# A change to a kernel

A Trainium2 kernel in raw Bass. Each change is traced through the code before it is run; then its result is given, and at the end why.

## The inputs

From the reference program:

~~~python
kernel_name = 'mk_adaln_attn_ffn_d2_seqx_r8_a56a9b'
~~~

The reference program's inputs, by name, type and shape:

~~~text
x: float32 [4, 256, 128]
cond_512: float32 [4, 64]
itok_BxS_0_999: int32 [4, 256]
itok_BxS_0_4: int32 [4, 256]
cond_64: float32 [4, 64]
fside_Bx32_0: float32 [4, 32]
mask_BxS_ik0: int32 [4, 256]
L0_cond_W_dec: float32 [64, 3870]
L0_cond_b_dec: float32 [3870]
L0_cond_V: float32 [30, 128]
L0_attn_Wq: float32 [128, 128]
L0_attn_bq: float32 [128]
L0_attn_Wk: float32 [128, 128]
L0_attn_bk: float32 [128]
L0_attn_Wv: float32 [128, 128]
L0_attn_bv: float32 [128]
L0_attn_Wproj: float32 [16, 128]
L0_attn_log_bandwidth: float32 [16]
L0_cond2_pw_g: float32 [125, 128]
L0_cond2_pw_b: float32 [125, 128]
L0_cond2_cp_g: float32 [5, 128]
L0_cond2_cp_b: float32 [5, 128]
L0_cond2_tm_g: float32 [5, 128]
L0_cond2_tm_b: float32 [5, 128]
L0_cond2_ms_g: float32 [3, 128]
L0_cond2_ms_b: float32 [3, 128]
L0_cond2_mem_W1: float32 [64, 128]
L0_cond2_mem_b1: float32 [128]
L0_cond2_mem_W2: float32 [128, 128]
L0_cond2_mem_b2: float32 [128]
L0_cond2_mem_g: float32 [128]
L0_cond2_mem_be: float32 [128]
L0_cond2_noi_W1: float32 [64, 128]
L0_cond2_noi_b1: float32 [128]
L0_cond2_noi_W2: float32 [128, 128]
L0_cond2_noi_b2: float32 [128]
L0_cond2_noi_g: float32 [128]
L0_cond2_noi_be: float32 [128]
L0_cond2_res_W1: float32 [32, 128]
L0_cond2_res_b1: float32 [128]
L0_cond2_res_W2: float32 [128, 128]
L0_cond2_res_b2: float32 [128]
L0_cond2_res_g: float32 [128]
L0_cond2_res_be: float32 [128]
L0_cond2_int_W1: float32 [768, 128]
L0_cond2_int_b1: float32 [128]
L0_cond2_int_W2: float32 [128, 128]
L0_cond2_int_b2: float32 [128]
L0_cond2_int_g: float32 [128]
L0_cond2_int_be: float32 [128]
L0_cond2_aw: float32 [6]
L0_ffn_W_in: float32 [128, 512]
L0_ffn_b_in: float32 [512]
L0_ffn_W_out: float32 [512, 128]
L0_ffn_b_out: float32 [128]
L1_cond_weight: float32 [128, 128]
L1_cond_bias: float32 [128]
L1_cond_affine_w: float32 [128, 64]
L1_cond_affine_b: float32 [128]
L1_attn_Wq: float32 [128, 128]
L1_attn_bq: float32 [128]
L1_attn_Wk: float32 [128, 128]
L1_attn_bk: float32 [128]
L1_attn_Wv: float32 [128, 128]
L1_attn_bv: float32 [128]
L1_attn_Wp: float32 [128, 128]
L1_attn_bp: float32 [128]
L1_attn_lambda_q1: float32 [8, 1, 8]
L1_attn_lambda_k1: float32 [8, 1, 8]
L1_attn_lambda_q2: float32 [8, 1, 8]
L1_attn_lambda_k2: float32 [8, 1, 8]
L1_cond2_k_aff_w: float32 [128, 64]
L1_cond2_k_aff_b: float32 [128]
L1_cond2_k_w: float32 [128, 128]
L1_cond2_k_b: float32 [128]
L1_cond2_o_aff_w: float32 [128, 64]
L1_cond2_o_aff_b: float32 [128]
L1_cond2_o_w: float32 [128, 128]
L1_cond2_o_b: float32 [128]
L1_ffn_wqkv: float32 [2, 128, 1536]
L1_ffn_q_scale: float32 [2, 64]
L1_ffn_k_scale: float32 [2, 64]
L1_ffn_wo: float32 [2, 512, 128]
L1_ffn_ln_g: float32 [2, 128]
L1_ffn_ln_b: float32 [2, 128]
L1_ffn_w1: float32 [2, 128, 682]
L1_ffn_b1: float32 [2, 682]
L1_ffn_w2: float32 [2, 341, 128]
L1_ffn_b2: float32 [2, 128]
~~~

## The kernel

This version passes the check below. Parts that the changes do not touch are left out, as marked.

~~~python
from contextlib import ExitStack
import numpy as np
import concourse.bass as bass
from concourse import mybir
F32 = mybir.dt.float32
BF16 = mybir.dt.bfloat16
I32 = mybir.dt.int32
ALU = mybir.AluOpType
ACT = mybir.ActivationFunctionType
AX = mybir.AxisListType
P = 128
B, S = 4, 256
TOK = B * S
NT = TOK // P
H = 16
HD = P // H
KDEC = 30
BANK = 512
DEPTH = 2
LH, LD = 8, 64
WIN = 64
FF = 512
HID = P * 4 * 2 // 3
GT = (HID + P - 1) // P
KEYS = P + WIN
# ... lines 26 to 28 left out
PACKS = [
# ... lines 30 to 34 left out
    + [(f"{s}_W1", P) for s, _ in STATES] + [(f"{s}_W2", P) for s, _ in STATES]
    + [("st_b1", 3), ("st_b2", 3), ("st_g", 3), ("st_be", 3)]
    + [("pw", 2 * P), ("cp", 2 * P), ("tm", 2 * P), ("ms", 2 * P), ("iota", 1)]
    + [("int_W1", 6 * P), ("int_W2", P), ("int_b1", 1), ("int_b2", 1), ("int_g", 1), ("int_be", 1)]
    + [("win_T", FF), ("b_in", FF // P), ("wout", FF), ("b_out", 1)],
    [(f"m{n}_{k}", c) for n in "cko" for k, c in (("wT", P), ("affT", P), ("affb", 1), ("b", 1))]
    + [("aq", P), ("ak", P), ("aqb", 1), ("akb", 1), ("av", P), ("avb", P), ("ap", P), ("apb", 1),
# ... lines 42 to 48 stand in the diff
    at, widths = {}, []
    for n, entries in enumerate(PACKS):
        c = 0
        for name, width in entries:
# ... lines 53 to 58 left out
def build_program(nc, packs, ids, tri, z_dram, qk_dram, out):
    ctx = ExitStack()
    with ctx:
# ... lines 62 to 74 left out
        def sem(name):
            name = place[name][0] if name in place else name
            if name not in sems:
                sems[name] = ctx.enter_context(nc.semaphore(name))
            return sems[name]
        def prepared(step):
            return sem(step), place[step][1]
        def sb(name, shape, dt=F32):
            return ctx.enter_context(nc.sbuf_tensor(name, shape, dt))
        arena = sb("arena", [P, ARENA])
        def at(first, count, rows=P):
            return arena[0:rows, first:first + count]
        wt = [at(12 * TOK, WIDTHS[0])] + [sb(f"pack{n}_sb", [P, WIDTHS[n]]) for n in range(1, len(PACKS))]
        def w(name, layer=None, rows=P):
            if layer is not None:
                n = LAYER0 + layer
            else:
                n = next(n for n in range(len(PACKS)) if (n, name) in COLS)
            c, width = COLS[n, name]
            return wt[n][0:rows, c:c + width]
        ps = ctx.enter_context(nc.psum_tensor("ps", [P, 8 * BANK], F32))
        def banks(first, count=2):
            return ps[:, first * BANK:(first + count) * BANK]
        halves = [slice(0, BANK), slice(BANK, TOK)]
# ... lines 99 to 101 left out
        x2T = sb("x2T", [P, TOK])
        x3T = sb("x3T", [P, TOK])
        fT = x1T
        idt = w("ident")
# ... lines 106 to 111 left out
        def small(n, rows=P):
            used[0] += n
            return sm[0:rows, used[0] - n:used[0]]
        def rep(ap, shape):
            return ap.to_broadcast(shape)
        mm = nc.tensor.matmul
        links = [0]
        def chained(dve):
            def link(ins):
                links[0] += 1
                ins.then_inc(sem("dve_chain"), 1)
                dve.wait_ge(sem("dve_chain"), links[0])
# ... lines 124 to 145 left out
        def dve_decode(dve):
            dve.wait_ge(sem("load0"), 16)
            dve.wait_ge(sem("u_product"), 1)
            dve.tensor_tensor(uT.rearrange("p (b k) -> p b k", b=B),
                              banks(0, 1)[:, 0:B * KDEC].rearrange("p (k b) -> p b k", b=B),
                              rep(w("bdec").unsqueeze(1), [P, B, KDEC]), ALU.add).then_inc(sem("u_ready"), 1)
            dve.tensor_scalar(u_last, banks(1, 1)[0:KDEC, 0:B], w("bdec_last", rows=KDEC), None,
                              ALU.add).then_inc(sem("u_ready"), 1)
        def act_decode(act):
            act.wait_ge(sem("u_ready"), 2)
            for b in range(B):
                act.wait_ge(sem("t_product"), b // 2 * 2 + 2)
                act.activation(tT[:, bat[b]], banks(2)[0:KDEC, bat[b]], ACT.Identity,
                               bias=u_last[:, b:b + 1]).then_inc(sem("t_ready"), 1)
            for n in range(2):
                act.wait_ge(sem("h_product"), n + 1)
                act.activation(hT[:, halves[n]], banks(4)[:, halves[n]], ACT.Copy).then_inc(sem("h_ready"), 1)
# ... lines 163 to 248 left out
        def act_bump_main(act, before):
            for n in range(2):
                act.wait_ge(sem("q_product"), n + 1)
                act.activation(qT[:, halves[n]], banks(0)[:, halves[n]], ACT.Identity,
                               bias=w("bq")).then_inc(sem("q_ready"), 1)
            before()
            act.wait_ge(sem("zk_ready"), 2)
            for h in range(H):
# ... lines 257 to 261 left out
                for b, jt in CHUNKS[:BY_ACT]:
                    act.activation(bump[h % 2][:, (2 * b + jt) * S:(2 * b + jt + 1) * S],
                                   zq_of(h, b), ACT.Abs,
                                   bias=zk_neg[:, (2 * b + jt) * H + h:(2 * b + jt) * H + h + 1]
# ... lines 266 to 286 left out
            dve.wait_ge(sem("v_product"), NT)
# ... lines 288 to 352 left out
        TABLES = [("pw", 125), ("tm", 5), ("ms", 3), ("cp", 5)]
# ... lines 354 to 442 left out
        def pe_adaln(pe):
            def gather(i):
                name, rows = TABLES[i]
# ... lines 446 to 465 left out
            for i, (wi, src, ready) in enumerate(parts):
                if ready:
                    pe.wait_ge(sem(ready), 1)
                for n in range(2):
                    last = mm(banks(0)[:, halves[n]], wi, src[:, halves[n]], start=(i == 0), stop=(i == 3),
                              skip_group_check=True)
# ... lines 472 to 479 left out
        def act_adaln(act):
# ... lines 481 to 484 left out
            for b in range(B):
                act.activation(zmid[:, bat[b]], banks(0)[:, bat[b]], ACT.Silu,
                               bias=int_bias[:, b:b + 1]).then_inc(sem("int_act"), 1)
            for n in range(2):
                act.wait_ge(sem("int_product2"), n + 1)
                act.activation(z2[:, halves[n]], banks(2)[:, halves[n]], ACT.Identity,
                               bias=w("int_b2")).then_inc(sem("z2_ready"), 1)
# ... lines 492 to 562 left out
        def dve_spread_max(dve, n):
# ... lines 564 to 567 left out
            top, scale, inv = (q_scale[n][:, i:i + 1] for i in range(3))
# ... lines 569 to 591 left out
        def act_quant_ffn(act):
            act.wait_ge(sem("gelu_scale"), 1)
            for f in range(NF):
                act.wait_ge(sem("hidden_product"), f + 1)
                act.activation(hidden[f], banks(2 * (f % 2)), ACT.Gelu, bias=w("b_in")[:, f:f + 1],
                               scale=gelu_scale[:, f:f + 1]).then_inc(sem("hidden_ready"), 1)
# ... lines 598 to 634 left out
        def act_modulation(act):
            act.wait_ge(*prepared("demod_product"))
            for i in range(3):
                act.activation(demod_ln[i], banks(6, 1)[:, 16 + i * B:16 + (i + 1) * B], ACT.Ln,
                               bias=eps_mod).then_inc(sem("demod_ln"), 1)
# ... lines 640 to 686 left out
                pool.memset(l_probs[n][:, :], 0.0).then_inc(sem("cleared"), 1)
        def pool_clear_stacks(pool):
            pool.wait_ge(*prepared("x1_ready"))
            pool.memset(v9, 1.0).then_inc(sem("cleared"), 1)
            pool.memset(max_wide, 0.0).then_inc(sem("cleared"), 1)
            pool.wait_ge(sem("ln_centred"), 6)
            pool.memset(q_st, 0.0).then_inc(sem("cleared"), 1)
            pool.memset(k_st, 0.0).then_inc(sem("cleared"), 1)
        UNITS = [(b, g) for b in range(B) for g in range(4)]
        PAIRS = [(b, g, pair) for b, g in UNITS for pair in range(2)]
        def stacked(st, h, first, count):
            return st[:, h * TOK + first:h * TOK + first + count]
        def pe_diff(pe):
# ... lines 700 to 722 left out
                last.then_inc(sem("scores"), 1)
# ... lines 724 to 727 left out
            def scores(u):
                b, g, pair = PAIRS[u]
                if u >= 2:
                    pe.wait_ge(sem("probs_ready"), u - 1)
                for x in range(2):
                    h = 4 * g + 2 * pair + x
                    bank = banks(2 * (u % 2) + x, 1)
                    for kt in range(2):
                        mm(bank[:, kt * S:(kt + 1) * S], stacked(k_st, h, b * S + kt * P, P), stacked(q_st, h, b * S, S),
                           start=(kt == 0), stop=False, skip_group_check=True)
                    last = mm(bank.rearrange("p (k q) -> p k q", k=2), rep(sel_bf[:, h:h + 1], [96, P]),
                              rep(z_parts[:, bat[b]].unsqueeze(1), [96, 2, S]), start=False, stop=True,
                              skip_group_check=True)
                last.then_inc(sem("scores_T"), 1)
            def values(n):
                b, g = UNITS[n]
                pe.wait_ge(sem("probs_ready"), 2 * n + 2)
                if n >= 2:
                    pe.wait_ge(sem("o_raw_ready"), n - 1)
                for kt in range(2):
                    for r in range(4):
                        last = mm(ps[32 * r:32 * r + HD + 1, (4 + n % 2) * BANK:(4 + n % 2) * BANK + S],
                                  v9v[:, 2 * b + kt, 4 * g + r, :],
                                  probs[(2 * n + r // 2) % 4][:, (2 * (r % 2) + kt) * S:(2 * (r % 2) + kt + 1) * S],
                                  start=(kt == 0), stop=(kt == 1))
                last.then_inc(sem("probs_used"), 1)
            def turn(b):
                pe.wait_ge(sem("o_raw_ready"), 4 * b + 4)
                if b:
                    pe.wait_ge(sem("o_tok_ready"), b)
                for it in range(2):
                    for g in range(4):
                        last = nc.tensor.transpose(banks(6)[:, (4 * it + g) * P:(4 * it + g + 1) * P],
                                                   o_raw[b % 2][:, g * S + it * P:g * S + (it + 1) * P], idt)
                last.then_inc(sem("o_turned"), 1)
# ... lines 763 to 780 left out
        def act_diff(act):
# ... lines 782 to 794 left out
            for n in range(2):
                act.activation(catT[:, halves[n]], banks(0)[:, halves[n]], ACT.Copy).then_inc(sem("catT_ready"), 1)
        def sync_stack(sp):
# ... lines 798 to 801 left out
            sp.wait_ge(sem("cleared"), 6)
            for half in range(2):
                for i, (st, parts) in enumerate(((q_st, Q_PARTS), (k_st, K_PARTS))):
                    src = qk_dram[i].rearrange("(h d) (n t) -> n d h t", d=HD, n=3)
                    for row, part in enumerate(parts):
                        sp.dma_start(st[row * HD:(row + 1) * HD].rearrange("p (h t) -> p h t", h=H)[:, :, halves[half]],
                                     src[part][:, :, halves[half]]).then_inc(sem(f"stacked{half}"), 16)
        def act_lambda(act):
            act.wait_ge(*prepared("lam_sum"))
            act.activation(lam_p[:, 0:16], lam_s, ACT.Exp).then_inc(sem("lam_exp"), 1)
# ... lines 812 to 828 left out
        def diff_output(dve, link, b):
# ... lines 830 to 833 left out
            dve.tensor_tensor(o_tok[:, bat[b]].rearrange("p (h c) -> p h c", c=HD), acc[:, :, 0:HD],
                              rep(rd.unsqueeze(2), [P, 2 * H, HD]), ALU.mult).then_inc(sem("o_tok_ready"), 1)
        def dve_diff(dve):
# ... lines 837 to 852 left out
            dve.wait_ge(sem("cleared"), 6)
            dve.tensor_tensor(v9v[:, :, :, 0:HD], banks(4).rearrange("p (t h c) -> p t h c", t=NT, h=H),
                              rep(w("avb").rearrange("p (h c) -> p h c", h=H).unsqueeze(1), [P, NT, H, HD]),
                              ALU.add).then_inc(sem("av_ready"), 1)
            nm = neg_max.rearrange("p (t h) -> p h t", t=NT)
            for u, (b, g) in enumerate(UNITS):
                dve.wait_ge(sem("scores"), u + 1)
                dve.tensor_reduce(nm[:, 4 * g:4 * g + 4, 2 * b:2 * b + 2],
                                  banks(4 * (u % 2), 4).rearrange("p (r q k) -> p r q k", r=4, q=2),
                                  AX.X, ALU.max, negate=True).then_inc(sem("neg_max"), 1)
# ... lines 863 to 871 left out
            for n, (b, g) in enumerate(UNITS):
# ... lines 873 to 875 left out
                dve.tensor_copy(o_raw[b % 2][:, g * S:(g + 1) * S],
                                ps[:, (4 + n % 2) * BANK:(4 + n % 2) * BANK + S]).then_inc(sem("o_raw_ready"), 1)
# ... lines 878 to 882 left out
            dve.scalar_tensor_tensor(ov[:, :, 0, :], ov[:, :, 1, :], lam_v[:, 1:2], ov[:, :, 0, :], ALU.mult,
                                     ALU.add).then_inc(sem("cat_ready"), 1)
            dve.wait_ge(sem("diff_product"), 2)
            dve.scalar_tensor_tensor(x3T[:], banks(2), w("apb"), x2T[:], ALU.add, ALU.add).then_inc(sem("x3_ready"), 1)
# ... lines 887 to 912 left out
        def act_token(act):
            act.wait_ge(sem("kx_T"), 1)
            src = banks(2).rearrange("p (t h c) -> p t h c", t=NT, h=H)
            act.activation(kxv[:, :, 0:H, :], src, ACT.Copy).then_inc(sem("kx_ready"), 1)
            act.activation(kxv[:, :, H:HX, :], src[:, :, 0:H - 1, :], ACT.Copy).then_inc(sem("kx_ready"), 1)
            act.wait_ge(sem("g_scores"), HALF + 1)
            for d in range(HALF + 1, H):
                act.activation(g_sv[:, :, 0:H - d, d], g_sv[:, :, d:H, H - d], ACT.Copy).then_inc(sem("g_mirror"), 1)
                act.activation(g_sv[:, :, H - d:H, d], g_sv[:, :, 0:d, H - d], ACT.Copy).then_inc(sem("g_mirror"), 1)
            act.wait_ge(*prepared("g_shifted"))
            act.activation(g_e, g_s, ACT.Exp, scale=HD ** -0.5).then_inc(sem("g_exp"), 1)
            act.wait_ge(sem("g_av_used"), H)
            act.activation(g_oT, banks(4), ACT.Copy).then_inc(sem("g_oT_ready"), 1)
        def pool_token(pool):
            pool.wait_ge(sem("kx_ready"), 2)
            for d in range(HALF + 1):
                if d >= 2:
# ... lines 930 to 935 stand in the diff
        def token_values(eng, d, name):
            if d >= 4:
                eng.wait_ge(sem("g_av_used"), d - 3)
            eng.tensor_tensor(g_av[d % 4].rearrange("p (t h c) -> p t h c", t=NT, h=H), kxv[:, :, d:d + H, :],
                              rep(g_e.rearrange("p (t h d) -> p t h d", t=NT, h=H)[:, :, :, d].unsqueeze(3), [P, NT, H, HD]),
                              ALU.mult).then_inc(sem(name), 1)
        def dve_token(dve):
# ... lines 943 to 945 left out
            for d in range(HALF + 1):
                dve.wait_ge(sem("g_product"), d + 1)
                dve.tensor_reduce(g_sv[:, :, :, d], g_prod[d % 2].rearrange("p (t h c) -> p t h c", t=NT, h=H), AX.X,
                                  ALU.add).then_inc(sem("g_scores"), 1)
            dve.wait_ge(sem("g_mirror"), 2 * (HALF - 1))
            dve.wait_ge(sem("g_scores"), HALF + 1)
# ... lines 952 to 954 left out
            dve.tensor_tensor(s3, s3, rep(g_m.unsqueeze(2), [P, NT * H, H]), ALU.subtract).then_inc(sem("g_shifted"), 1)
            dve.wait_ge(sem("g_exp"), 1)
            link(dve.tensor_reduce(g_m, e3, AX.X, ALU.add))
            link(dve.reciprocal(g_den, g_m))
            dve.tensor_tensor(e3, e3, rep(g_den.unsqueeze(2), [P, NT * H, H]), ALU.mult).then_inc(sem("g_weights"), 1)
            dve.wait_ge(*prepared("g_weights"))
            for d in range(H):
                if d % 3 != 2:
                    token_values(dve, d, "g_av_dve")
# ... lines 964 to 985 stand in the diff
            pool.wait_ge(sem("load7"), 16)
            for l in range(DEPTH):
                pool.wait_ge(sem(f"load{LAYER0 + l}"), 16)
                for i, (table, scale) in enumerate((("cosq", "qs"), ("sinq", "qsr"), ("cosk", "ks"), ("sink", "ksr"))):
                    pool.tensor_scalar(rope[l][:, i * S:(i + 1) * S], w(table), w(scale, l), None,
                                       ALU.mult).then_inc(sem("rope_ready"), 1)
        def shifted(ap):
            v = ap[64:P].rearrange("p (b s) -> p b s", b=B)
            return v[:, :, 0:1], v[:, :, 1:S], v[:, :, 0:S - 1]
        def dve_shift(dve, dst, src, name):
            first, rest, _ = shifted(dst)
            _, _, before = shifted(src)
            dve.memset(first, 0.0)
            dve.tensor_copy(dst[0:64], src[0:64])
            dve.tensor_copy(rest, before).then_inc(sem(name), 1)
        def pe_local(pe, l):
            lu, l8 = l * NU, 8 * l
            pe.wait_ge(sem(f"load{LAYER0 + l}"), 16)
# ... lines 1004 to 1054 stand in the diff
                    pe.wait_ge(sem("l_probs_ready"), lu + u - 1)
# ... lines 1056 to 1112 stand in the diff
            last.then_inc(sem("wo_product"), 1)
            pe.wait_ge(sem("h2s_ready"), l + 1)
            pe_norm(pe, 3 + l, h2s)
            pe.wait_ge(sem("h2n_ready"), 2 * l + 2)
            gt = GT * l
            for i in range(GT):
# ... lines 1119 to 1131 left out
            for i in range(GT):
                pe.wait_ge(sem("gated_ready"), gt + max(i, 1) + 1)
                for n in range(2):
                    last = mm(banks(4)[:, halves[n]], w("w2", l)[:, tile[i]], gated[i][:, halves[n]], start=(i == 0),
                              stop=(i == GT - 1), skip_group_check=True)
            last.then_inc(sem("w2_product"), 1)
        def act_local(act, l):
# ... lines 1139 to 1175 stand in the diff
                if i == 2:
                    act.wait_ge(sem("gated_ready"), GT * l + 1)
                act.activation(gate[i % 2], banks(4 * (i % 2) + 2), ACT.Gelu,
                               bias=w("b1", l)[:, GT + i:GT + i + 1]).then_inc(sem("gate_ready"), 1)
        def pool_local(pool, l):
# ... lines 1181 to 1187 stand in the diff
            src = fT
            if l == 0:
                dve.wait_ge(*prepared("f_ready"))
            else:
# ... lines 1192 to 1252 stand in the diff
            dve_shift(dve, h2s, fmid, "h2s_ready")
            dve_norm(dve, 3 + l, h2s, h2n, "h2_normed")
            for n in range(2):
                dve.wait_ge(sem("h2_normed"), 2 * l + n + 1)
                dve.tensor_scalar(h2n[:, halves[n]], h2n[:, halves[n]], w("lng", l), w("lnb", l), ALU.mult,
                                  ALU.add).then_inc(sem("h2n_ready"), 1)
            for i in range(GT):
                dve.wait_ge(sem("gate_ready"), GT * l + i + 1)
# ... lines 1261 to 1263 left out
            dve.scalar_tensor_tensor(fT[:], banks(4), w("b2", l), fmid, ALU.add, ALU.add).then_inc(sem("f_out"), 1)
            if l == DEPTH - 1:
                dve.wait_ge(sem("f_out"), DEPTH)
                dve.tensor_tensor(x3T[:], x3T[:], fT[:], ALU.add).then_inc(sem("out_ready"), 1)
# ... lines 1268 to 1287 left out
        def _(sp):
# ... lines 1289 to 1301 left out
        def _(pool):
# ... lines 1303 to 1311 left out
        def _(pe):
# ... lines 1313 to 1322 left out
        def _(act):
# ... lines 1324 to 1333 left out
        def _(dve):
# ... lines 1335 to 1343 left out
def tables():
    half = np.arange(0, LD, 2, dtype=np.float32)
# ... lines 1346 to 1350 left out
    scale = np.concatenate([base[None, :].astype(np.float64) ** power[:, None]] * 2, axis=1)
# ... lines 1352 to 1354 left out
    return {k: np.tile(v.T, (2, 1)).astype(np.float32) for k, v in got.items()}
def kernel(**inputs):
# ... lines 1357 to 1361 left out
    def row(v):
        return np.tile(v.reshape(1, -1), (P, 1))
# ... lines 1364 to 1376 left out
    wproj = np.tile(a["L0_attn_Wproj"].reshape(H, H, HD).transpose(2, 1, 0).reshape(HD, H * H), (H, 1))
    logbw = np.zeros((P, 1 + H), np.float32)
    logbw[:, 1:] = a["L0_attn_log_bandwidth"]
    sel = np.zeros((96, H), np.float32)
    for part in range(3):
        logbw[32 * part:32 * part + H, 0] = a["L0_attn_log_bandwidth"]
# ... lines 1383 to 1388 stand in the diff
        "bdec_last": col(bdec[P]), "x": a["x"].reshape(TOK, P).T, "vdec": a["L0_cond_V"],
        "wq": a["L0_attn_Wq"].T, "wk": a["L0_attn_Wk"].T, "wv": a["L0_attn_Wv"].T,
        "bq": col(a["L0_attn_bq"]), "bk": col(a["L0_attn_bk"]), "bv": row(a["L0_attn_bv"]),
        "wproj": wproj, "same_head": np.repeat(np.eye(H, dtype=np.float32), HD, axis=0), "logbw": logbw, "sel": sel,
        "ident": np.eye(P, dtype=np.float32), "mean": np.full((P, P), 1.0 / P, np.float32), "small": small,
        "ones_row": np.ones((1, P), np.float32),
        "cond64": a["cond_64"].T, "fside": a["fside_Bx32_0"].T, "aw": row(cond2["aw"]),
        "iota": col(np.arange(P, dtype=np.float32)),
        "int_W1": by_tile(cond2["int_W1"]), "int_W2": cond2["int_W2"],
        "win_T": by_tile(a["L0_ffn_W_in"].T), "b_in": by_tile(col(a["L0_ffn_b_in"])),
        "wout": by_tile(a["L0_ffn_W_out"]), "b_out": col(a["L0_ffn_b_out"]),
        "aq": a["L1_attn_Wq"].T, "ak": a["L1_attn_Wk"].T, "aqb": col(a["L1_attn_bq"]), "akb": col(a["L1_attn_bk"]),
        "av": a["L1_attn_Wv"].T, "avb": row(a["L1_attn_bv"]), "ap": a["L1_attn_Wp"].T, "apb": col(a["L1_attn_bp"]),
# ... lines 1402 to 1408 stand in the diff
        for k, src, turn in (("wT", "w", 1), ("affT", "aff_w", 1), ("affb", "aff_b", 0), ("b", "b", 0)):
            v = a[f"L1_cond2_{m}_{src}"]
            named[f"m{m}_{k}"] = v.T if turn else col(v)
    for k in ("b1", "b2", "g", "be"):
        named[f"st_{k}"] = np.stack([cond2[f"{s}_{k}"] for s, _ in STATES], axis=1)
        named[f"int_{k}"] = col(cond2[f"int_{k}"])
    for s, _ in STATES:
# ... lines 1416 to 1419 left out
    for l in range(DEPTH):
        f = {k[len("L1_ffn_"):]: v[l] for k, v in a.items() if k.startswith("L1_ffn_")}
        layers.append({
# ... lines 1423 to 1425 left out
            "qs": np.tile(col(f["q_scale"]), (2, 1)), "ks": np.tile(col(f["k_scale"]), (2, 1)),
            "qsr": np.tile(col(f["q_scale"]), (2, 1)), "ksr": np.tile(col(f["k_scale"]), (2, 1)),
# ... lines 1428 to 1451 left out
~~~

## The check

Each version is built for the chip and then run in the instruction-level simulator with its race detector on. The run must end, and the outputs must be finite and agree with the reference within bounds. A version can fail by a data race, a semaphore race, a deadlock, NaN or inf, wrong values, a read of memory that it has not written, or a refusal by the build. The simulator fills memory that was never written with NaN and refuses most reads of bytes that still belong to an earlier tile.

## Change 1, to the kernel above

~~~diff
--- before.py
+++ after.py
@@ -42,7 +42,7 @@
        ("lam", 4 * 64)],
 ] + [[("qkv", 12 * P), ("qrot", 4 * P), ("krot", 4 * P), ("wo", 4 * P), ("w1", 2 * GT * P), ("b1", 2 * GT),
       ("w2", GT * P), ("b2", 1), ("qs", 1), ("ks", 1), ("qsr", 1), ("ksr", 1), ("lng", 1), ("lnb", 1)]
-     ] * DEPTH + [[("cosq", S), ("sinq", S), ("cosk", S), ("sink", S), ("pair", 2)]]
+     ] * DEPTH + [[("cosq", S), ("sinq", S), ("cosk", S), ("sink", S), ("pair", 32)]]
 ROPE = len(PACKS) - 1
 LAYER0 = ROPE - DEPTH
 def pack_columns():
@@ -930,6 +930,7 @@
                     pool.wait_ge(sem("g_scores"), d - 1)
                 pool.tensor_tensor(g_prod[d % 2].rearrange("p (t h c) -> p t h c", t=NT, h=H), kxv[:, :, 0:H, :],
                                    kxv[:, :, d:d + H, :], ALU.mult).then_inc(sem("g_product"), 1)
+            pool_clear_queries(pool)
             pool.wait_ge(*prepared("g_weights"))
             for d in range(2, H, 3):
                 token_values(pool, d, "g_av_pool")
@@ -964,22 +965,22 @@
             dve.wait_ge(sem("o_product"), 1)
             dve_modulated(dve, 2, 0, fT, "f_ready")
         hs = at(0, TOK)
-        qkT = [at((1 + j) * TOK, TOK) for j in range(8)]
-        l_sq = [at(17 * TOK, TOK), at(18 * TOK, TOK)]
-        l_rot = [at(19 * TOK, TOK), at(20 * TOK, TOK)]
-        v_l = at(9 * TOK, NT * FF)
-        lo_tok = at(13 * TOK, NT * FF)
-        loT = [qkT[j] for j in range(4)]
-        l_probs = [sb(f"l_probs{i}", [P, 4 * 2 * P]) for i in range(2)]
-        l_probsT = [at(21 * TOK, TOK), at(22 * TOK, TOK)]
-        ss, rn, rq8 = small(NT * H), small(NT * H), small(NT * LH)
-        l_nmax, l_bias, l_den, l_rden = ([small(4), small(4)] for _ in range(4))
+        k_l = [at((1 + j) * TOK, TOK) for j in range(4)]
+        v_l = at(5 * TOK, NT * FF)
+        q_l = [at(i * TOK, TOK) for i in (13, 14, 15, 16, 17, 18, 20, 21)]
+        l_sq = [at(i * TOK, TOK) for i in (9, 10, 19, 8)]
+        l_rot = [at(11 * TOK, TOK), at(12 * TOK, TOK)]
+        norm_q, norm_k = at(22 * TOK, TOK), at(9 * TOK, TOK)
+        loT = [at((9 + j) * TOK, TOK) for j in range(4)]
+        l_probs = [sb(f"l_probs{i}", [P, 4 * 2 * P]) for i in range(2)] + [x2T]
+        l_probsT = [at(19 * TOK, TOK), at(22 * TOK, TOK)]
+        rq8 = small(NT * LH)
+        l_nmax, l_bias, l_den, l_rden = ([small(4) for _ in range(3)] for _ in range(4))
+        LOG_SCALE = 20
         rope = [sb("rope", [P, 4 * S]), wt[ROPE][:, 0:4 * S]]
-        gated = [at((13 + i) * TOK, TOK) for i in range(GT)]
-        gate = [at(16 * TOK, TOK), at(17 * TOK, TOK)]
-        h2s = at(3 * TOK, TOK)
-        h2n = at(4 * TOK, TOK)
-        fmid = at(5 * TOK, TOK)
+        h2s, h2n, fmid = at(3 * TOK, TOK), at(4 * TOK, TOK), at(5 * TOK, TOK)
+        gated = [at((6 + i) * TOK, TOK) for i in range(GT)]
+        gate = [at(9 * TOK, TOK), at(10 * TOK, TOK)]
         LUNITS = [(t, hg) for t in range(NT) for hg in range(2)]
         NU = len(LUNITS)
         def pool_rope(pool):
@@ -1004,51 +1005,68 @@
             pe.wait_ge(sem("load7"), 16)
             pe.wait_ge(sem("hs_ready"), l + 1)
             qkv = w("qkv", l)
-            def norms(j):
-                pe.wait_ge(sem("l_square"), l8 + j + 1)
-                for t in range(NT):
-                    last = mm(banks(6, 1)[:, t * H + 2 * j:t * H + 2 * j + 2], l_sq[j % 2][:, tile[t]], w("pair"),
-                              start=True, stop=True)
+            def norms(n):
+                pe.wait_ge(sem("l_square"), l8 + 4 * n + 4)
+                if l + n:
+                    pe.wait_ge(sem("ss_ready"), 2 * l + n)
+                for half in range(2):
+                    for j in range(4):
+                        last = mm(ps[32 * j:32 * j + 32, (6 + half) * BANK:(7 + half) * BANK], w("pair"),
+                                  l_sq[j][:, halves[half]], start=True, stop=True)
                 last.then_inc(sem("l_norms"), 1)
+            def v_product(t):
+                if t == 0:
+                    pe.wait_ge(sem("l_square"), l8 + 8)
+                if t >= 4:
+                    pe.wait_ge(sem("v_l_ready"), NT * l + t - 3)
+                mm(banks(t % 4, 1), hs[:, tile[t]], qkv[:, 8 * P:12 * P], start=True,
+                   stop=True).then_inc(sem("v_l_product"), 1)
             for j in range(8):
                 if l8 + j >= 2:
                     pe.wait_ge(sem("l_square"), l8 + j - 1)
-                    pe.wait_ge(sem("l_cos"), l8 + j - 1)
                 for n in range(2):
                     last = mm(banks(2 * (j % 2))[:, halves[n]], qkv[:, j * P:(j + 1) * P], hs[:, halves[n]],
                               start=True, stop=True)
                 last.then_inc(sem("l_plain"), 1)
                 if l8 + j >= 1:
                     pe.wait_ge(sem("l_sin"), l8 + j)
+                if l and j == 0:
+                    pe.wait_ge(sem("f_out"), l)
                 rot = w("qrot" if j < 4 else "krot", l)[:, (j % 4) * P:(j % 4 + 1) * P]
                 for n in range(2):
                     last = mm(banks(4)[:, halves[n]], rot, hs[:, halves[n]], start=True, stop=True)
                 last.then_inc(sem("l_rotated"), 1)
-                if j:
-                    norms(j - 1)
-            norms(7)
-            for t in range(NT):
-                if t >= 2 or t == 1:
-                    if t >= 2:
-                        pe.wait_ge(sem("v_l_ready"), NT * l + t - 1)
-                    if t == 1:
-                        pe.wait_ge(sem("l_cos"), l8 + 8)
-                        pe.wait_ge(sem("l_square"), l8 + 8)
-                mm(banks(7 if t % 2 == 0 else 0, 1), hs[:, tile[t]], qkv[:, 8 * P:12 * P],
-                   start=True, stop=True).then_inc(sem("v_l_product"), 1)
-            pe.wait_ge(sem("rn_ready"), l + 1)
+                if j == 4:
+                    norms(0)
+            v_product(0)
+            v_product(1)
+            norms(1)
+            for t in range(2, NT):
+                v_product(t)
+            pe.wait_ge(sem("rn_ready"), 2 * l + 1)
+            pe.wait_ge(sem("l_sin"), l8 + 8)
             for j in range(4):
-                pe.wait_ge(sem("l_sin"), l8 + 8)
-                if j >= 1:
-                    pe.wait_ge(sem("k_normed"), 4 * l + max(j - 1, 1))
-                for t in range(NT):
+                if j == 1:
+                    pe.wait_ge(sem("ss_ready"), 2 * l + 2)
+                if j == 2:
+                    pe.wait_ge(sem("rn_ready"), 2 * l + 2)
+                    for t in range(NT):
+                        last = nc.tensor.transpose(banks(0)[:, tile[t]], norm_q[:, tile[t]], idt)
+                    last.then_inc(sem("norm_turned"), 1)
+                if j >= 2:
+                    pe.wait_ge(sem("k_normed"), 4 * l + j - 1)
+                for n in range(2):
                     for x in range(2):
-                        c = t * H + LH + 2 * j + x
-                        last = mm(banks(2 + 2 * (j % 2))[x * LD:(x + 1) * LD, tile[t]], rep(rn[:, c:c + 1], [P, LD]),
-                                  idt, start=True, stop=True)
+                        last = mm(banks(4 + 2 * (j % 2))[x * LD:(x + 1) * LD, halves[n]],
+                                  rep(idt[:, 32 * j + x:32 * j + x + 1], [P, LD]), norm_k[:, halves[n]],
+                                  start=True, stop=True)
                 last.then_inc(sem("k_norm_spread"), 1)
+                if j == 0:
+                    pe.wait_ge(sem("v_l_ready"), NT * (l + 1))
             pe.wait_ge(sem("k_normed"), 4 * l + 4)
-            pe.wait_ge(sem("v_l_ready"), NT * (l + 1))
+            pe.wait_ge(sem("rq_ready"), l + 1)
+            pe.wait_ge(sem("q_placed"), 8 * (l + 1))
+            pe.wait_ge(sem("cleared"), 15)
             def scores(u):
                 t, hg = LUNITS[u]
                 if u >= 2:
@@ -1056,57 +1074,50 @@
                 n = KEYS if t % 2 else P
                 k0 = (t + 1) * P - n
                 for i in range(4):
-                    j, half = 2 * hg + i // 2, i % 2
-                    o = (2 * (u % 2) + half) * BANK + (i // 2) * KEYS
-                    mm(ps[:, o:o + n], qkT[j][64 * half:64 * half + 64, tile[t]],
-                       qkT[4 + j][64 * half:64 * half + 64, k0:k0 + n], start=True, stop=False,
-                       tile_position=(64 * half, 0), skip_group_check=True)
+                    h = 4 * hg + i
+                    o = (2 * (u % 2) + i % 2) * BANK + (i // 2) * KEYS
+                    mm(ps[:, o:o + n], q_l[h][:, tile[t]], k_l[h // 2][:, k0:k0 + n], start=True, stop=False,
+                       skip_group_check=True)
                     last = mm(ps[:, o:o + n], ident_bf[:], tri_sb[:, KEYS - n:KEYS], start=False, stop=True,
                               skip_group_check=True)
                 last.then_inc(sem("l_scores"), 1)
             def turn(u):
-                pe.wait_ge(sem("l_probs_ready"), lu + u + 1)
+                t, hg = LUNITS[u]
+                pe.wait_ge(sem("l_scaled"), lu + u + 1)
                 if lu + u >= 1:
-                    pe.wait_ge(sem("l_probsT_ready"), 2 * (lu + u))
+                    pe.wait_ge(sem("l_turn_act"), lu + u)
+                    pe.wait_ge(sem("l_turn_dve"), lu + u)
                 for i in range(4):
-                    for c in range(2):
+                    for c in range(1 - t % 2, 2):
                         last = nc.tensor.transpose(banks(4)[:, (2 * i + c) * P:(2 * i + c + 1) * P],
-                                                   l_probs[u % 2][:, (2 * i + c) * P:(2 * i + c + 1) * P], idt)
+                                                   l_probs[u % 3][:, (2 * i + c) * P:(2 * i + c + 1) * P], idt)
                 last.then_inc(sem("l_turned"), 1)
             def values(u):
                 t, hg = LUNITS[u]
-                pe.wait_ge(sem("l_probsT_ready"), 2 * (lu + u) + 2)
+                pe.wait_ge(sem("l_turn_act"), lu + u + 1)
+                pe.wait_ge(sem("l_turn_dve"), lu + u + 1)
                 if lu + u >= 2:
                     pe.wait_ge(sem("lo_ready"), lu + u - 1)
-                for i in range(4):
-                    o = (6 + u % 2) * BANK + i * LD
-                    h = 4 * hg + i
-                    pt = l_probsT[u % 2]
-                    if t % 2:
-                        mm(ps[:, o:o + LD], pt[:, 2 * i * P:(2 * i + 1) * P],
-                           v_l[:, (t - 1) * FF + h * LD:(t - 1) * FF + (h + 1) * LD], start=True, stop=False)
-                    last = mm(ps[:, o:o + LD], pt[:, (2 * i + 1) * P:(2 * i + 2) * P],
-                              v_l[:, t * FF + h * LD:t * FF + (h + 1) * LD], start=(t % 2 == 0), stop=True)
+                for pair in range(2):
+                    for c in range(1 - t % 2, 2):
+                        for x in range(2):
+                            i = 2 * pair + x
+                            v0 = (t - 1 + c) * FF + (4 * hg + i) * LD
+                            last = mm(ps[x * LD:(x + 1) * LD, (6 + u % 2) * BANK + pair * P:(6 + u % 2) * BANK + (pair + 1) * P],
+                                      v_l[:, v0:v0 + LD], l_probsT[u % 2][:, (2 * i + c) * P:(2 * i + c + 1) * P],
+                                      start=(c == 1 - t % 2), stop=(c == 1), skip_group_check=True)
                 last.then_inc(sem("l_values"), 1)
             scores(0)
-            for u in range(NU):
-                if u + 1 < NU:
-                    scores(u + 1)
-                turn(u)
-                if u:
-                    values(u - 1)
-            values(NU - 1)
+            scores(1)
+            for u in range(2, NU + 3):
+                if u < NU:
+                    scores(u)
+                if u < NU + 2:
+                    turn(u - 2)
+                if u >= 3:
+                    values(u - 3)
+            pe.wait_ge(sem("lo_ready"), lu + NU)
             for j in range(4):
-                if j == 0:
-                    pe.wait_ge(sem("lo_ready"), lu + NU)
-                if j >= 2:
-                    pe.wait_ge(sem("loT_ready"), 4 * l + j - 1)
-                for t in range(NT):
-                    last = nc.tensor.transpose(banks(2 * (j % 2))[:, tile[t]],
-                                               lo_tok[:, t * FF + j * P:t * FF + (j + 1) * P], idt)
-                last.then_inc(sem("lo_T"), 1)
-            for j in range(4):
-                pe.wait_ge(sem("loT_ready"), 4 * l + j + 1)
                 for n in range(2):
                     last = mm(banks(4)[:, halves[n]], w("wo", l)[:, tile[j]], loT[j][:, halves[n]], start=(j == 0),
                               stop=(j == 3), skip_group_check=True)
@@ -1139,37 +1150,56 @@
             lu, l8 = l * NU, 8 * l
             for j in range(8):
                 act.wait_ge(sem("l_cos"), l8 + j + 1)
-                if l8 + j >= 2:
-                    act.wait_ge(sem("l_norms"), l8 + j - 1)
-                act.activation(l_sq[j % 2], banks(2 * (j % 2)), ACT.Square).then_inc(sem("l_square"), 1)
-            for t in range(NT):
+                if l8 + j >= 4:
+                    act.wait_ge(sem("l_norms"), 2 * l + (j // 4))
+                act.activation(l_sq[j % 4], banks(2 * (j % 2)), ACT.Square).then_inc(sem("l_square"), 1)
+                if 1 <= j <= 4:
+                    act.wait_ge(sem("l_roped"), l8 + j)
+                    if j == 1:
+                        act.wait_ge(sem("cleared"), 15)
+                    for x in range(2):
+                        rows = slice(x * LD, (x + 1) * LD)
+                        act.activation(q_l[2 * (j - 1) + x][rows], k_l[j - 1][rows], ACT.Copy).then_inc(sem("q_placed"), 1)
+            for t in range(4):
                 act.wait_ge(sem("v_l_product"), NT * l + t + 1)
-                act.activation(v_l[:, t * FF:(t + 1) * FF], banks(7 if t % 2 == 0 else 0, 1),
-                               ACT.Copy).then_inc(sem("v_l_ready"), 1)
-            act.wait_ge(sem("ss_ready"), l + 1)
-            act.activation(rn, ss, ACT.Sqrt).then_inc(sem("norm_root"), 1)
+                act.activation(v_l[:, t * FF:(t + 1) * FF], banks(t % 4, 1), ACT.Copy).then_inc(sem("v_l_ready"), 1)
+            for n in (1, 0):
+                act.wait_ge(sem("ss_ready"), 2 * l + n + 1)
+                act.activation((norm_q, norm_k)[n], (norm_q, norm_k)[n], ACT.Ln,
+                               scale=2.0 ** LOG_SCALE).then_inc(sem("norm_log"), 1)
+            for i, n in enumerate((1, 0)):
+                act.wait_ge(sem("norm_log"), 2 * l + i + 1)
+                act.activation((norm_q, norm_k)[n], (norm_q, norm_k)[n], ACT.Exp, scale=-0.5,
+                               bias=w("small")[:, 4:5]).then_inc(sem("rn_ready"), 1)
+            for t in range(4, NT):
+                act.wait_ge(sem("v_l_product"), NT * l + t + 1)
+                act.activation(v_l[:, t * FF:(t + 1) * FF], banks(t % 4, 1), ACT.Copy).then_inc(sem("v_l_ready"), 1)
+            def turned(u):
+                act.wait_ge(sem("l_turned"), lu + u + 1)
+                if lu + u >= 2:
+                    act.wait_ge(sem("l_values"), lu + u - 1)
+                half, c = slice(0, BANK), 1 - LUNITS[u][0] % 2
+                act.activation(l_probsT[u % 2][:, half].rearrange("p (i c) -> p i c", i=2)[:, :, c * P:],
+                               banks(4, 1).rearrange("p (i c) -> p i c", i=2)[:, :, c * P:],
+                               ACT.Copy).then_inc(sem("l_turn_act"), 1)
             for u, (t, hg) in enumerate(LUNITS):
                 n = KEYS if t % 2 else P
                 act.wait_ge(sem("l_bias_ready"), lu + u + 1)
-                act.wait_ge(sem("cleared"), 2)
-                if lu + u >= 2:
-                    act.wait_ge(sem("l_turned"), lu + u - 1)
-                    act.wait_ge(sem("lo_ready"), lu + u - 1)
-                if u < 2:
-                    pass
+                act.wait_ge(sem("cleared"), 15)
+                if lu + u >= 3:
+                    act.wait_ge(sem("l_turned"), lu + u - 2)
+                    act.wait_ge(sem("l_rden_ready"), lu + u - 2)
                 for i in range(4):
                     o = (2 * (u % 2) + i % 2) * BANK + (i // 2) * KEYS
                     h = 4 * hg + i
-                    last = act.activation(l_probs[u % 2][:, (2 * i + 2) * P - n:(2 * i + 2) * P], ps[:, o:o + n], ACT.Exp,
-                                          bias=l_bias[u % 2][:, i:i + 1], scale=rq8[:, t * LH + h:t * LH + h + 1],
-                                          accum_out=l_den[u % 2][:, i:i + 1])
+                    last = act.activation(l_probs[u % 3][:, (2 * i + 2) * P - n:(2 * i + 2) * P], ps[:, o:o + n], ACT.Exp,
+                                          bias=l_bias[u % 3][:, i:i + 1], scale=rq8[:, t * LH + h:t * LH + h + 1],
+                                          accum_out=l_den[u % 3][:, i:i + 1])
                 last.then_inc(sem("l_probs_ready"), 1)
-                act.wait_ge(sem("l_turned"), lu + u + 1)
-                act.activation(l_probsT[u % 2][:, 0:BANK], banks(4, 1), ACT.Copy).then_inc(sem("l_probsT_ready"), 1)
-            for j in range(1, 4, 2):
-                act.wait_ge(sem("lo_T"), 4 * l + j + 1)
-                act.wait_ge(sem("loT_ready"), 4 * l + j)
-                act.activation(loT[j], banks(2 * (j % 2)), ACT.Copy).then_inc(sem("loT_ready"), 1)
+                if u >= 2:
+                    turned(u - 2)
+            turned(NU - 2)
+            turned(NU - 1)
             act_norm(act, 3 + l)
             for i in range(GT):
                 act.wait_ge(sem("w1_product"), GT * l + i + 1)
@@ -1181,7 +1211,16 @@
             for j in range(8):
                 pool.wait_ge(sem("l_sin"), 8 * l + j + 1)
                 pool.wait_ge(sem("l_cos"), 8 * l + j + 1)
-                pool.tensor_tensor(qkT[j], qkT[j], l_rot[j % 2], ALU.add).then_inc(sem("l_roped"), 1)
+                pool.tensor_tensor(k_l[j % 4], k_l[j % 4], l_rot[j % 2], ALU.add).then_inc(sem("l_roped"), 1)
+            for u, (t, hg) in enumerate(LUNITS):
+                pool.wait_ge(sem("l_rden_ready"), l * NU + u + 1)
+                n = KEYS if t % 2 else P
+                v = l_probs[u % 3].rearrange("p (i c) -> p i c", i=4)[:, :, 2 * P - n:]
+                pool.tensor_tensor(v, v, rep(l_rden[u % 3].unsqueeze(2), [P, 4, n]), ALU.mult).then_inc(sem("l_scaled"), 1)
+        def pool_clear_queries(pool):
+            for h in range(LH):
+                pool.memset(q_l[h], 0.0).then_inc(sem("cleared"), 1)
+            pool.memset(x2T[:], 0.0).then_inc(sem("cleared"), 1)
         def dve_local(dve, l):
             link = chained(dve)
             lu, l8 = l * NU, 8 * l
@@ -1192,61 +1231,75 @@
                 dve.wait_ge(sem("f_out"), 1)
             dve_shift(dve, hs, src, "hs_ready")
             dve.wait_ge(sem("rope_ready"), 4 * l + 4)
+            def sum_squares(n):
+                dve.wait_ge(sem("l_norms"), 2 * l + n + 1)
+                dve.tensor_scalar((norm_q, norm_k)[n], banks(6), 1e-24, None, ALU.max).then_inc(sem("ss_ready"), 1)
             for j in range(8):
                 cos, sin = (rep(rope[l][:, i * S:(i + 1) * S].unsqueeze(1), [P, B, S]) for i in ((0, 1) if j < 4 else (2, 3)))
                 dve.wait_ge(sem("l_plain"), l8 + j + 1)
-                dve.tensor_tensor(qkT[j].rearrange("p (b s) -> p b s", b=B),
+                if j >= 4:
+                    dve.wait_ge(sem("q_placed"), 8 * l + 2 * (j - 3))
+                dve.tensor_tensor(k_l[j % 4].rearrange("p (b s) -> p b s", b=B),
                                   banks(2 * (j % 2)).rearrange("p (b s) -> p b s", b=B), cos, ALU.mult).then_inc(sem("l_cos"), 1)
                 dve.wait_ge(sem("l_rotated"), l8 + j + 1)
                 if l8 + j >= 2:
                     dve.wait_ge(sem("l_roped"), l8 + j - 1)
                 dve.tensor_tensor(l_rot[j % 2].rearrange("p (b s) -> p b s", b=B),
                                   banks(4).rearrange("p (b s) -> p b s", b=B), sin, ALU.mult).then_inc(sem("l_sin"), 1)
-            dve.wait_ge(sem("l_norms"), l8 + 8)
-            dve.tensor_scalar(ss, banks(6, 1)[:, 0:NT * H], 1e-24, None, ALU.max).then_inc(sem("ss_ready"), 1)
-            dve.wait_ge(sem("norm_root"), l + 1)
-            dve.reciprocal(rn, rn).then_inc(sem("rn_ready"), 1)
-            dve.wait_ge(sem("rn_ready"), l + 1)
-            link(dve.tensor_scalar(rq8.rearrange("p (t h) -> p t h", t=NT), rn.rearrange("p (t h) -> p t h", t=NT)[:, :, 0:LH],
-                                   8.0, None, ALU.mult))
-            dve.wait_ge(sem("l_roped"), l8 + 8)
+                if j == 5:
+                    sum_squares(0)
+            sum_squares(1)
             for j in range(4):
+                dve.wait_ge(sem("l_roped"), l8 + j + 5)
                 dve.wait_ge(sem("k_norm_spread"), 4 * l + j + 1)
-                dve.tensor_tensor(qkT[4 + j], qkT[4 + j], banks(2 + 2 * (j % 2)), ALU.mult).then_inc(sem("k_normed"), 1)
+                dve.tensor_tensor(k_l[j], k_l[j], banks(4 + 2 * (j % 2)), ALU.mult).then_inc(sem("k_normed"), 1)
+                if j == 1:
+                    dve.wait_ge(sem("norm_turned"), l + 1)
+                    dve.tensor_scalar(rq8.rearrange("p (t j x) -> p t j x", t=NT, j=4),
+                                      banks(0).rearrange("p (t j c) -> p t j c", t=NT, j=4)[:, :, :, 0:2], 8.0, None,
+                                      ALU.mult).then_inc(sem("rq_ready"), 1)
+            dve.wait_ge(sem("rq_ready"), l + 1)
             def shift_max(u):
                 t, hg = LUNITS[u]
                 n = KEYS if t % 2 else P
                 dve.wait_ge(sem("l_scores"), lu + u + 1)
                 sv = banks(2 * (u % 2), 2).rearrange("p (x c) -> p x c", x=2)[:, :, 0:2 * KEYS].rearrange(
                     "p x (y k) -> p x y k", y=2)[:, :, :, 0:n]
+                if lu + u >= 3:
+                    dve.wait_ge(sem("l_probs_ready"), lu + u - 2)
+                nmax = l_nmax[u % 3]
+                link(dve.tensor_reduce(nmax.rearrange("p (y x) -> p x y", x=2), sv, AX.X, ALU.max, negate=True))
+                dve.tensor_tensor(l_bias[u % 3], nmax, rq8[:, t * LH + 4 * hg:t * LH + 4 * hg + 4],
+                                  ALU.mult).then_inc(sem("l_bias_ready"), 1)
+            def over_sum(u):
+                dve.wait_ge(sem("l_probs_ready"), lu + u + 1)
+                if lu + u >= 3:
+                    dve.wait_ge(sem("l_scaled"), lu + u - 2)
+                dve.reciprocal(l_rden[u % 3], l_den[u % 3]).then_inc(sem("l_rden_ready"), 1)
+            def turned(u):
+                dve.wait_ge(sem("l_turned"), lu + u + 1)
                 if lu + u >= 2:
-                    dve.wait_ge(sem("l_probs_ready"), lu + u - 1)
-                nmax = l_nmax[u % 2]
-                link(dve.tensor_reduce(nmax.rearrange("p (y x) -> p x y", x=2), sv, AX.X, ALU.max, negate=True))
-                dve.tensor_tensor(l_bias[u % 2], nmax, rq8[:, t * LH + 4 * hg:t * LH + 4 * hg + 4],
-                                  ALU.mult).then_inc(sem("l_bias_ready"), 1)
+                    dve.wait_ge(sem("l_values"), lu + u - 1)
+                half, c = slice(BANK, TOK), 1 - LUNITS[u][0] % 2
+                dve.tensor_copy(l_probsT[u % 2][:, half].rearrange("p (i c) -> p i c", i=2)[:, :, c * P:],
+                                banks(5, 1).rearrange("p (i c) -> p i c", i=2)[:, :, c * P:]).then_inc(sem("l_turn_dve"), 1)
             def output(u):
                 t, hg = LUNITS[u]
-                link(dve.reciprocal(l_rden[u % 2], l_den[u % 2]))
                 dve.wait_ge(sem("l_values"), lu + u + 1)
-                o = lo_tok[:, t * FF + 4 * hg * LD:t * FF + (4 * hg + 4) * LD]
-                dve.tensor_tensor(o.rearrange("p (h c) -> p h c", h=4),
-                                  ps[:, (6 + u % 2) * BANK:(6 + u % 2) * BANK + 4 * LD].rearrange("p (h c) -> p h c", h=4),
-                                  rep(l_rden[u % 2].unsqueeze(2), [P, 4, LD]), ALU.mult).then_inc(sem("lo_ready"), 1)
+                for pair in range(2):
+                    last = dve.tensor_copy(loT[2 * hg + pair][:, tile[t]],
+                                           ps[:, (6 + u % 2) * BANK + pair * P:(6 + u % 2) * BANK + (pair + 1) * P])
+                last.then_inc(sem("lo_ready"), 1)
             shift_max(0)
-            for u in range(NU):
+            for u in range(NU + 3):
                 if u + 1 < NU:
                     shift_max(u + 1)
-                dve.wait_ge(sem("l_turned"), lu + u + 1)
-                dve.tensor_copy(l_probsT[u % 2][:, BANK:TOK], banks(5, 1)).then_inc(sem("l_probsT_ready"), 1)
-                if u:
-                    output(u - 1)
-            output(NU - 1)
-            for j in range(0, 4, 2):
-                dve.wait_ge(sem("lo_T"), 4 * l + j + 1)
-                if j:
-                    dve.wait_ge(sem("loT_ready"), 4 * l + j)
-                dve.tensor_copy(loT[j], banks(2 * (j % 2))).then_inc(sem("loT_ready"), 1)
+                if u < NU:
+                    over_sum(u)
+                if 2 <= u < NU + 2:
+                    turned(u - 2)
+                if u >= 3:
+                    output(u - 3)
             dve.wait_ge(sem("wo_product"), l + 1)
             dve.tensor_tensor(fmid, src[:], banks(4), ALU.add).then_inc(sem("fmid_ready"), 1)
             dve.wait_ge(sem("fmid_ready"), l + 1)
@@ -1383,6 +1436,7 @@
         sel[32 * part:32 * part + H] = np.eye(H)
     small = np.zeros((P, 8), np.float32)
     small[:, 0], small[:, 1], small[:, 2:] = 1e-5, 1e-8, 1.0
+    small[:, 4] = 10 * np.log(2.0)
     cond2 = {k[len("L0_cond2_"):]: v for k, v in a.items() if k.startswith("L0_cond2_")}
     named = {
         "cond": a["cond_512"].T, "cond512": a["cond_512"].T, "wdec": wdec.transpose(0, 2, 1).reshape(64, -1), "bdec": bdec[:P],
@@ -1402,7 +1456,7 @@
         "lam": row(np.concatenate([a[f"L1_attn_lambda_{k}"].reshape(-1) for k in ("q1", "k1", "q2", "k2")])),
         "mc_wT": a["L1_cond_weight"].T, "mc_affT": a["L1_cond_affine_w"].T, "mc_affb": col(a["L1_cond_affine_b"]),
         "mc_b": col(a["L1_cond_bias"]),
-        "pair": np.repeat(np.eye(2, dtype=np.float32), LD, axis=0),
+        "pair": np.tile(np.repeat(np.eye(2, dtype=np.float32), LD, axis=0), (1, 16)),
         **tables(),
     }
     for m in "ko":
~~~

### Trace

1. Diff, in order.
 - `pair` widens from 2 to 32 columns.
 - `pool_clear_queries` is added to `pool_token`: eight `q_l` tiles and `x2T`, nine `cleared` increments.
 - Arena map: k_l 1-4, v_l 5-8, q_l 13-18, 20, 21, l_sq 9, 10, 19, 8, l_rot 11-12, norm_q 22, norm_k 9, loT 9-12, l_probsT 19, 22, gated 6-8, gate 9-10. l_probs gains `x2T`.
 - PE: norms into banks 6-7, v into banks 0-3, norm transpose, spread on banks 4-7, a three-deep unit pipeline.
 - ACT: squares, `q_placed`, Ln/Exp, half the turn. Pool: `l_scaled`. DVE: the matching parts. Host: `small[:, 4]`, tiled `pair`.

2. Norm algebra. `pair` is [128, 32] with column c equal to the indicator of head c%2. The matmul gives rows 32j..32j+31 of banks 6 and 7, so four j fill all 128 partitions. No row read by `banks(6)` is unwritten, and all are finite. The four outputs lie in four quadrants, so each start flag clears only its own. Ln(2^20·ss), then exp(-0.5·ln + 10·ln2), gives ss^-0.5; `small[:, 4]` is 10·ln2. Spread: the broadcast column 32j+x of the identity picks norm_k row 32j+x. rq8: the transposed column 32j+x lands at t·8+2j+x, the index `t * LH + h` expects. Values agree.

3. First loop, l=0. Could it lock? PE j=4 waits `l_square` 3, `l_sin` 4, then norms(0) waits `l_square` 4. ACT square 4 waits `l_norms` 1. DVE j=4 waits `q_placed` 2, set by ACT j=1 after `l_roped` 1; DVE j=7 waits 8, set by ACT j=4, which needs `l_cos` 5 and `l_norms` 1, both earlier. `sum_squares(0)` after j=5 waits `l_norms` 1. norms(1) waits `l_square` 8 and `ss_ready` 1. Every target has an earlier source. The dropped `l_cos` wait is carried by ACT, which waits `l_cos` before each square.

4. v and the roots. v_product(4..7) waits `v_l_ready` 1..4, all made before ACT reaches Ln. ACT waits `ss_ready` 2, from norms(1), which PE issues after v_product(1). Exp order is n=1 then 0, so `rn_ready` 2l+1 means norm_k and 2l+2 norm_q, as PE uses them. The j=0 spread on banks 4-5 follows `l_sin` 8; j=1 on banks 6-7 follows `ss_ready` 2l+2; the transpose into banks 0-1 follows `v_l_ready` NT(l+1), waited at the end of j=0; j=2 and j=3 follow `k_normed` 1 and 2. scores(0) follows `rq_ready`, so DVE has left banks 0-1.

5. Aliases within a layer. l_sq[3] is tile 8, also v_l for t=6, 7: ACT writes t=6 after `v_l_product` 7, and PE issues norms(1) before v_product(2). The Trainium skill's tensor engine page has matmuls start and complete in program order, so the read is over. norm_k over l_sq[0]: written after `l_norms` 2. l_probsT[1] over norm_q: written after `l_turned` 2, behind the norm transpose on PE. loT[2..3] over l_rot: DVE waited `l_roped` 8. loT[0] over norm_k: written after `l_values`, behind the spreads.

6. Unit pipeline. u=0: DVE shift_max(0), shift_max(1), over_sum(0). PE scores(2) waits `l_probs_ready` 1, and turn(0) waits `l_scaled` 1, which needs `l_rden_ready` 1. ACT u=2 runs Exp(2) then turned(0); DVE u=2 runs shift_max(3), over_sum(2), turned(0). PE u=3 issues scores(3) before turn(1), so shift_max(3) is fed; values(0) then waits both turn counts at 1. Middle trip, PE u=5: values(2) waits `lo_ready` 1 from DVE u=3, whose shift_max(4) needs scores(4), issued at PE u=4. Tail: PE turns 14 and 15 at u=16, 17; ACT runs turned(14) and turned(15) after its loop; DVE ends with output(15) at u=18. No cycle.

7. Three slots. Exp(3) over slot 0 waits `l_turned` 1 and `l_rden_ready` 1, covering the probabilities and l_den. over_sum(3) waits `l_scaled` 1 for l_rden. l_bias waits `l_probs_ready` 1. At l=1, u=0 the last user of slot 0 is unit 15 while the wait asks only 14; is that open? ACT itself ran turned(15), waiting `l_turned` 16, before the layer ended, and DVE's output(15) hangs from `l_values` 16 and so from `l_scaled` 16. Closed by transitivity.

8. Masked columns. Odd t writes columns 64..255 of each 256; columns 0..63 must be zero. l_probs[0..1] were cleared at first and `x2T` now is. Even t transposes and copies only c=1, so stale left halves are not read.

9. Values and output. Out rows x·64, columns pair·128: head 4hg+2pair+x goes to loT[2hg+pair], rows x·64, matching the tile order of `wo`. Starts for x=0 and x=1 lie in different quadrants. The start for pair 1 clears bits over pair 0, already summed; the Trainium skill's PSUM page says bits and not data are cleared, so DVE reads pair 0 intact.

10. PSUM overlap between engines. ACT reads bank 4 and DVE bank 5; PE's next turn waits both. scores(u+2) waits `l_probs_ready`; Exp waits `l_bias_ready`, so DVE and ACT do not meet in one bank. Banks 6 and 7 alternate under `lo_ready`.

11. `cleared`. Before: two l_probs, v9, max_wide, q_st, k_st, which is the 6 waited for. Plus 8 plus 1 gives 15. ACT and PE wait 15. All increments come from Pool, so no mixed sources show.

12. Riskiest place: the clears run while the token stage is alive. Is tile 13-18, 20 or 21 a token buffer? The allocations of `g_s`, `g_av`, `kxv` and `g_prod` are left out. The chosen list skips 19 and 22, which the diff gives to `l_sq`, `norm_q` and `l_probsT`, and no printed line shows where the token buffers lie. `x2T` is last read in print at `x3_ready`; `kx_ready`, which Pool waited for, presumably follows it through the unseen PE lines.

13. Second layer. The zero halves of q_l must survive layer 0: gate is now 9-10, gated 6-8, h2s, h2n and fmid 3-5, none in 13-21. Scratch of `dve_norm` is left out. Layer 1 starts after `f_out`, so fmid (5), gated (6-8) and gate (9-10) are free before v_l and l_sq are rewritten.

14. Legality. Pool touches only SBUF. The transpose, spread and pair operands are fp32 throughout. SBUF grows by 120 bytes in the rope pack while `small` use shrinks by 240 columns; a total cannot be formed. Net new semaphore names are about four.

15. Weighing. No printed line gives a fault: counts, slots, banks and layout agree in both layers. The riskiest new access is the early clearing of `q_l` and `x2T`, ordered by the `cleared` 15 waits for later readers and by `kx_ready` for earlier ones, with unseen allocations as the remaining doubt; a fault there would appear as a data race. The forecast is a pass.

Verdict before the run: it passes the check (chance of passing: 77 in 100).

### Result

The version passed the check.

## Why change 1 passed

A near version failed with a data race:

~~~text
RaceCondition: Serialization hazard (Pool instruction with Q7 core 4 writing SBUF partitions 64-79 then Pool instruction with Q7 core 0 writing SBUF partitions 64-79): the earlier instruction is Pool instruction #32 and engine Pool is only synchronized with Pool instructions through #30 when the current instruction issues; two Q7 cores both reading, or both writing, the same 16 SBUF partitions at the same time can corrupt data and hang the Pool engine (seen on trn2 hardware). Make the Pool engine wait for the earlier instruction's completion before it issues the current one.
Earlier instruction:
[cut]
~~~

From that version to this one (the hunks that bear on the fault; 4 others are left out):

~~~diff
--- before.py
+++ after.py
@@ -1156,4 +1154,11 @@
                     act.wait_ge(sem("l_norms"), 2 * l + (j // 4))
                 act.activation(l_sq[j % 4], banks(2 * (j % 2)), ACT.Square).then_inc(sem("l_square"), 1)
+                if 1 <= j <= 4:
+                    act.wait_ge(sem("l_roped"), l8 + j)
+                    if j == 1:
+                        act.wait_ge(sem("cleared"), 15)
+                    for x in range(2):
+                        rows = slice(x * LD, (x + 1) * LD)
+                        act.activation(q_l[2 * (j - 1) + x][rows], k_l[j - 1][rows], ACT.Copy).then_inc(sem("q_placed"), 1)
             for t in range(4):
                 act.wait_ge(sem("v_l_product"), NT * l + t + 1)
@@ -1207,13 +1212,5 @@
                 pool.wait_ge(sem("l_sin"), 8 * l + j + 1)
                 pool.wait_ge(sem("l_cos"), 8 * l + j + 1)
-                if j < 4:
-                    if l:
-                        pool.wait_ge(sem("l_scores"), l * NU)
-                    for x in range(2):
-                        rows = slice(x * LD, (x + 1) * LD)
-                        pool.tensor_tensor(q_l[2 * j + x][rows], k_l[j][rows], l_rot[j % 2][rows],
-                                           ALU.add).then_inc(sem("l_roped"), 1)
-                else:
-                    pool.tensor_tensor(k_l[j - 4], k_l[j - 4], l_rot[j % 2], ALU.add).then_inc(sem("l_roped"), 1)
+                pool.tensor_tensor(k_l[j % 4], k_l[j % 4], l_rot[j % 2], ALU.add).then_inc(sem("l_roped"), 1)
             for u, (t, hg) in enumerate(LUNITS):
                 pool.wait_ge(sem("l_rden_ready"), l * NU + u + 1)
@@ -1223,5 +1220,5 @@
         def pool_clear_queries(pool):
             for h in range(LH):
-                pool.memset(q_l[h][LD * (1 - h % 2):LD * (2 - h % 2)], 0.0).then_inc(sem("cleared"), 1)
+                pool.memset(q_l[h], 0.0).then_inc(sem("cleared"), 1)
             pool.memset(x2T[:], 0.0).then_inc(sem("cleared"), 1)
         def dve_local(dve, l):
~~~

The easiest place to break was Pool. The GPSIMD page says consecutive Pool instructions are no barrier between Q7 cores, and the message adds that two cores both writing the same 16 partitions can corrupt data and hang Pool.

Cores count from the operand's start partition. In the near version, `pool.memset(q_l[h][LD * (1 - h % 2):LD * (2 - h % 2)], 0.0)` starts at 64 for h = 0, so core 0 writes 64-79. A full-width Pool instruction before it writes those partitions with core 4.

The message is cut before it names the pair. Likely #32 is the last `g_product` multiply and the current instruction is that first memset. The loop ends at d = 8, and its wait on `g_scores` 7 proves d = 6 done. Two multiplies then stay open, which fits "through #30".

Here `pool.memset(q_l[h], 0.0)` starts at 0, so each core keeps its own 16 partitions. The other half-height Pool writes, `q_l[2 * j + x][rows]`, are gone too: Pool adds the whole of `k_l[j % 4]`, and ACT copies the halves after `l_roped` and `cleared` 15. Whether those half-height adds would have raced as well depends on waits that are not printed; no run shows it.

On a chip. No chip run of this version is shown, and a pass in the simulator leaves that open.

The trace in hindsight. The forecast was right. The slot, bank and count walk of steps 3 to 10 carried it, and step 11's `cleared` 15 orders the full-height clears before ACT's copies.



The trace never asked which Q7 core writes which partitions. Step 14 stopped at "Pool touches only SBUF", so the risk the near version hit was left unclosed.

Step 12 rested on left-out allocations and "presumably"; step 13 left the scratch of `dve_norm` open. The pass settles both for the simulator's check only.

To carry over. When Pool instructions are added or cut to part of the partitions, count the Q7 cores from each operand's start partition. A start-64 write after a start-0 write on the same partitions needs a wait or an explicit drain that covers the earlier one's completion.
